# A change to a kernel

A Trainium2 kernel in raw Bass. Each change is traced through the code before it is run; then its result is given, and at the end why.

## The inputs

From the reference program:

~~~python
kernel_name = 'mk_vit_tower_d2_tok_img768_r4_24424e'
~~~

The reference program's inputs, by name, type and shape:

~~~text
x: float32 [64, 3, 64, 64]
L0_tok_ln_gamma: float32 [3840]
L0_tok_ln_beta: float32 [3840]
L0_tok_w: float32 [3840, 192]
L0_tok_b: float32 [192]
L0_attn_w_qkv: float32 [192, 576]
L0_attn_b_qkv: float32 [576]
L0_attn_scale: float32 [12]
L0_attn_w_proj: float32 [192, 192]
L0_attn_b_proj: float32 [192]
L0_ffn_gumbel_weights: float32 [3]
L0_ffn_n1l_g: float32 [192]
L0_ffn_n1l_b: float32 [192]
L0_ffn_n1s_g: float32 [192]
L0_ffn_n1s_b: float32 [192]
L0_ffn_w_qkv: float32 [192, 576]
L0_ffn_w_proj: float32 [192, 192]
L0_ffn_b_proj: float32 [192]
L0_ffn_n2l_g: float32 [192]
L0_ffn_n2l_b: float32 [192]
L0_ffn_n2s_g: float32 [192]
L0_ffn_n2s_b: float32 [192]
L0_ffn_w_fc1: float32 [192, 768]
L0_ffn_b_fc1: float32 [768]
L0_ffn_w_fc2: float32 [768, 192]
L0_ffn_b_fc2: float32 [192]
L1_attn_W_attn: float32 [576, 192]
L1_attn_W_out: float32 [192, 192]
L1_attn_lambda_q1: float32 [8]
L1_attn_lambda_k1: float32 [8]
L1_attn_lambda_q2: float32 [8]
L1_attn_lambda_k2: float32 [8]
L1_ffn_Wg: float32 [192, 4]
L1_ffn_bg: float32 [4]
L1_ffn_We: float32 [4, 192, 8]
L1_ffn_be: float32 [4, 8]
L1_ffn_W1: float32 [4, 8, 192, 768]
L1_ffn_b1: float32 [4, 8, 768]
L1_ffn_W2: float32 [4, 8, 768, 192]
L1_ffn_b2: float32 [4, 8, 192]
~~~

## The kernel

This version passes the check below. Parts that the changes do not touch are left out, as marked.

~~~python
from contextlib import ExitStack
import numpy as np
import concourse.bass as bass
from concourse import mybir
from concourse.alu_op_type import AluOpType as ALU
ACT = mybir.ActivationFunctionType
F32 = mybir.dt.float32
U32 = mybir.dt.uint32
I32 = mybir.dt.int32
AX_X = mybir.AxisListType.X
P = 128
B, NCH, IMG, PATCH = 64, 3, 64, 16
SIDE = IMG // PATCH
NTOK = SIDE * SIDE
TOK = B * NTOK
T = TOK // P
TB = P // NTOK
QUAD = 32
QB = QUAD // NTOK
D = 192
HC = D // 2
H, HH, HD = 12, 6, 16
HALF = TOK // 2
IB = B // 2
HID = 768
MC = HID // P
NSH = 5
NF = NCH * ((PATCH + 2) ** 2 - 4)
FC, FP = 8, NF // 8
NPATCH = PATCH * PATCH * NSH * NCH
KEEP = (D, D // 2, D // 3)
G, E, KG, KE = 4, 8, 2, 4
NE = G * E
EPS_LN, EPS_GATE = 1e-5, 1e-6
LAMBDA_INIT = 0.8 - 0.6 * float(np.exp(-0.3 * 12))
KSEL = KG * KE
SLOTS = TOK + P
META = 1 + NE
ROWN = D + META
GROUPS = ((0, 4), (4, 8))
NEG = -1.0e30
def tower_order():
    def attn(L, lo, hi):
        return [("av", L, s) for s in range(lo, hi)]
    def last(lo, hi):
        return [("D", "D", s) for s in range(lo, hi)]
    return (
        [("tok", "T", 0), ("ln", "A", 0), ("xT", "A", 0), ("tok", "T", 1), ("qk", "A", 0), ("ln", "A", 1), ("V", "A", 0),
         ("front", "A", 0), ("xT", "A", 1), ("qk", "A", 1), ("V", "A", 1), ("gumbel", "B", 0), ("back", "A", 0)]
        + attn("A", 0, 2) + [("front", "A", 1)] + attn("A", 2, 3) + [("back", "A", 1)] + attn("A", 3, 7)
        + [("ln", "z", 0)] + attn("A", 7, 8) + [("ln", "B", 0)] + attn("A", 8, 9) + [("xT", "B", 0), ("qk", "B", 0)]
        + attn("A", 9, T + 3) + [("V", "B", 0), ("front", "B", 0), ("ln", "z", 1), ("ln", "B", 1), ("back", "B", 0), ("xT", "B", 1), ("qk", "B", 1)]
        + attn("B", 0, 2) + [("V", "B", 1), ("front", "B", 1)] + attn("B", 2, 3) + [("back", "B", 1)] + attn("B", 3, 7)
        + [("ln", "M", 0)] + attn("B", 7, 8) + [("lambda", "D", 0)] + attn("B", 8, 9) + [("xT", "M", 0), ("fc1", "M", 0)]
# ... lines 55 to 57 left out
def pixel_layout():
    order = [(c, i, j) for c in range(NCH) for i in range(-1, PATCH + 1) for j in range(-1, PATCH + 1)
             if not (i in (-1, PATCH) and j in (-1, PATCH))]
    moves = [(0, 0), (0, -1), (0, 1), (-1, 0), (1, 0)]
    rows = np.full((NSH, NF), -1, np.int64)
    for f, (c, i, j) in enumerate(order):
        for v, (di, dj) in enumerate(moves):
            pi, pj = i - di, j - dj
            if 0 <= pi < PATCH and 0 <= pj < PATCH:
                rows[v, f] = (pi * PATCH + pj) * NSH * NCH + v * NCH + c
    return order, rows
def repeat(ap, axis, n):
    ap = ap.unsqueeze(axis)
    shape = list(ap.shape)
    shape[axis] = n
    return ap.broadcast_to(shape)
def vit_tower(nc, a, out):
    ctx = ExitStack()
    with ctx:
        def sb(name, shape, dtype=F32):
            return ctx.enter_context(nc.sbuf_tensor(name, shape, dtype))
        dispatch = nc.dram_tensor("dispatch", (NE * SLOTS, ROWN), F32, kind="Internal").ap()
        summed = nc.dram_tensor("summed", (TOK + P, D), F32, kind="Internal").ap()
        sems = {}
        def sem(name):
            if name not in sems:
                sems[name] = ctx.enter_context(nc.semaphore(name))
            return sems[name]
        ident = sb("ident", [P, P])
        ones = sb("ones", [P, P])
        blockmask = sb("blockmask", [P, QB])
        headmask = sb("headmask", [HC, HH])
        selfmask = sb("selfmask", [HC, NTOK])
        tri = sb("tri", [P, E * E])
        cnt = sb("cnt", [FP, FC])
        gamma5 = sb("gamma5", [FP, NSH, FC])
        beta5 = sb("beta5", [FP, NSH, FC])
        minus_half = sb("minus_half", [P, T])
        rows_sb = sb("rows_sb", [1, 2048])
        cols_sb = sb("cols_sb", [HC, 24])
        b1_sb = sb("b1_sb", [P, MC])
        gum = sb("gum", [P, 5])
        lamv = sb("lamv", [P, 4, 8])
        lam = sb("lam", [P, 8])
        headfac = sb("headfac", [P, 2, H])
        wab = sb("wab", [HC, 2 * 2 * 3 * D])
        weights = {L: wab[:, n * 6 * D:(n + 1) * 6 * D].rearrange("p (k n) -> p k n", k=2) for n, L in enumerate("AB")}
        weights["D"] = sb("wqkvD", [HC, 2, 3 * D])
        wout = {L: sb(f"wout{L}", [HC, 2, D]) for L in "ABDS"}
        w1 = sb("w1", [HC, 2, HID])
        w2 = sb("w2", [P, MC, D])
        w2small = sb("w2small", [P, MC * sum(KEEP)])
        w2s = [w2small[:, MC * sum(KEEP[:i]):MC * sum(KEEP[:i + 1])].rearrange("p (m n) -> p m n", m=MC) for i in range(3)]
        mo_w1 = [w1, wab[:, 0:2 * HID].rearrange("p (k m) -> p k m", k=2)]
        mo_w2 = [w2, w2small[:, 0:MC * D].rearrange("p (m d) -> p m d", m=MC)]
        mo_b1 = [sb(f"mo_b1{u}", [P, MC]) for u in range(2)]
        slot1 = sb("slot1", [P, NE])
        prefix = sb("prefix", [P, P])
        steps = sb("steps", [P, T - 1])
        slots_u = sb("slots_u", [P, T, KSEL], U32)
        starts = sb("starts", [P, NE + 1], I32)
        counts = sb("counts", [P, NE], I32)
# ... lines 120 to 125 left out
        v_space = sb("v_space", [P, T * D + FC])
        V = v_space[:, 0:T * D].rearrange("p (t d) -> p t d", t=T)
        xT = sb("xT", [HC, 2, TOK])
        osb = sb("osb", [P, 2, D])
        oT = sb("oT", [HC, 2, 2, P])
        stats = sb("stats", [P, T, 6])
        mv = sb("mv", [P, T, 2])
        rstd = sb("rstd", [P, T])
        numbers = sb("numbers", [P, T + 1])
        tokst = sb("tokst", [P, T, 4])
        tmpt = sb("tmpt", [P, 2, D])
        colsum = sb("colsum", [P, D])
        cbias = sb("cbias", [P, D])
        smx = sb("smx", [HC, 2, IB])
        ssum = sb("ssum", [HC, 2, IB])
        srec = sb("srec", [HC, 2, IB])
        arena = sb("arena", [P, 24320])
        at = [0]
        def view(parts, n):
            v = arena[0:parts, at[0]:at[0] + n]
            at[0] += n
            return v
        xf = view(FP, FC * TOK).rearrange("p (c t) -> p c t", c=FC)
        xsq = view(FP, FC * TOK).rearrange("p (c t) -> p c t", c=FC)
        w5 = view(FP, NSH * FC * D).rearrange("p (c v n) -> p c v n", c=FC, v=NSH)
        weff = v_space[0:FP, :].rearrange("p (c n) -> p c n", c=FC)
        foldsum = z[0:FP, 0, :]
        betasum = z[0:FP, 1:1 + NSH, :]
        betaprod = xn[0:FP, 0:NSH, :]
        at[0] = 0
        qbd = [view(HC, IB * HC).rearrange("p (b h i) -> p b h i", b=IB, h=HH) for _ in range(4)]
        prob = view(HC, 2 * B * NTOK).rearrange("p (f n x) -> p f n x", f=2, n=2)
        ptbd = [view(P, H * QUAD).rearrange("p (h b i) -> p h b i", h=H, b=QB) for _ in range(2)]
        qk = view(HC, 4 * TOK).rearrange("p (o n x) -> p o n x", o=4, n=2)
        at[0] = 0
        qkD = view(P, T * 2 * D).rearrange("p (t n) -> p t n", t=T)
        prodS = [view(P, H * H * HD) for _ in range(2)]
        prodV = [view(P, H * H * HD) for _ in range(2)]
        scD = [view(P, 2 * H * H) for _ in range(3)]
        mxD = [view(P, 2 * H) for _ in range(3)]
        peff = [view(P, H * H) for _ in range(2)]
        oD = [view(P, D) for _ in range(2)]
        at[0] = 0
        hT_large = view(P, MC * HALF).rearrange("p (m t) -> p m t", m=MC)
        at[0] = 3072 + 4 * 2304 + 3 * 288 + 3 * 24 + 2 * 144 + 2 * 192
        hT = [view(P, MC * HALF).rearrange("p (m t) -> p m t", m=MC) for _ in range(3)] + [hT_large]
        at[0] = 3072 + 4 * 2304 + 3 * 288 + 3 * 24 + 2 * 144 + 2 * 192
        cmpa = view(P, 4 * NE * E)
        cmpb = view(P, 4 * NE * E)
        gwork = view(P, 2 * 4 * (G + NE) + 4 * (1 + G))
        lgG = view(P, 4 * G).rearrange("p (r e) -> p r e", e=G)
        lgE = view(P, 4 * NE).rearrange("p (r e) -> p r e", e=E)
        sel = view(P, T * NE).rearrange("p (t e) -> p t e", t=T)
        earlier = view(P, (T + 1) * NE).rearrange("p (t e) -> p t e", t=T + 1)
        key = view(P, 4 * NE).rearrange("p (t e) -> p t e", t=4)
        top8 = view(P, T * KSEL).rearrange("p (t k) -> p t k", t=T)
        tiles_f = view(P, 3 * NE).rearrange("p (a e) -> p a e", a=3)
        tilecmp = view(P, NE * (T - 1)).rearrange("p (e k) -> p e k", e=NE)
        cT = view(NE, T * P).rearrange("p (t x) -> p t x", t=T)
        y = view(P, T * D).rearrange("p (t d) -> p t d", t=T)
        xrow = view(P, T * ROWN).rearrange("p (t n) -> p t n", t=T)
        padrow = view(P, ROWN)
        assert at[0] <= 24320
        at[0] = 0
        mo_hT = view(P, MC * P).rearrange("p (m t) -> p m t", m=MC)
        mo_x = view(P, ROWN)
        mo_xT = view(HC, 2 * P).rearrange("p (k t) -> p k t", k=2)
        mo_meta = view(P, 2 * META)
        mo_res = view(P, D)
        gparts = {}
        gat = 0
        for which, r_, n_ in (("G", 4, G), ("E", 4 * G, E)):
            for part, size in (("sel", r_ * n_), ("d", r_ * n_), ("mx", r_)):
                v = gwork[:, gat:gat + size]
                gparts[which, part] = v.rearrange("p (r e) -> p r e", e=n_) if part != "mx" else v
                gat += size
        def gview(which, part):
            return gparts[which, part]
        bank = [ctx.enter_context(nc.psum_tensor(f"bank{i}", [P, 512], F32)) for i in range(8)]
# ... lines 205 to 207 left out
        def use(b, *key):
            uses[key] = (b, used[b])
            used[b] += 1
        def claim(*key):
            b, k = uses[key]
            if k:
                nc.tensor.wait_ge(free[b], k)
            return bank[b]
        def filled(eng, *key):
            b, k = uses[key]
            eng.wait_ge(full[b], k + 1)
            return bank[b]
        def was_read(eng, *key):
            b, k = uses[key]
            eng.wait_ge(free[b], k + 1)
        def full_of(*key):
            return full[uses[key][0]]
        def free_of(*key):
            return free[uses[key][0]]
        ORDER = tower_order()
        def plan(step, L, n):
# ... lines 229 to 232 left out
            elif step == "xT":
                for k in range(2):
                    use(2 + k, L, "xT", n, k)
            elif step == "qk":
                for o in range(4):
                    use(4 + o % 2, L, "qk", n, o)
            elif step == "V":
                for t in tiles:
# ... lines 241 to 254 left out
            elif step == "fc1":
                for i in (3,) if n == 0 else (2, 1, 0):
                    for m in range(MC):
                        use(2 + m, "fc1", i, m)
            elif step == "fc2":
                for t in tiles:
                    use(t % 2, "fc2", t)
            elif step == "qkv":
                for t in tiles:
                    use(4 + t % 2, L, "qk", t)
                    use(t % 2, L, "V", t)
            elif step == "D":
# ... lines 267 to 284 left out
        def load(eng, lot, dst, src):
            lots[lot] = lots.get(lot, 0) + 16
            eng.dma_start(dst, src).then_inc(sem(f"in_{lot}"), 16)
        LOT = {"const": 16 * 12, "A": 16 * 2, "B": 16 * 2, "D": 16 * 2, "mlp": 16 * 2, "small": 16 * 7,
               "route": 16 * 2}
        def loaded(eng, lot):
            eng.wait_ge(sem(f"in_{lot}"), LOT[lot])
        halves = "(k p) n -> p k n"
        MAXT = KSEL * T + NE
        ACC0 = 16
        def load_expert(eng, u, e):
            one = bass.ds(e, 1)
            eng.dma_start(mo_w1[u][:], a["moe_w1"][one].rearrange("o (k p) n -> p (o k) n", p=HC)).then_inc(sem(f"in_expert{u}"), 16)
            eng.dma_start(mo_w2[u][:], a["moe_w2"][one].rearrange("o (m p) n -> p (o m) n", p=P)).then_inc(sem(f"in_expert{u}"), 16)
            eng.dma_start(mo_b1[u][:], a["moe_b1"][one].rearrange("o p m -> p (o m)")).then_inc(sem(f"in_expert{u}"), 16)
# ... lines 300 to 358 left out
        ROW = {"tokb": 0, "bqkvA": D, "boutA": 4 * D, "boutB": 5 * D, "b2": 6 * D, "route": 7 * D,
               "boutS": 7 * D + 64, "b2S": 8 * D + 64}
        COL = {"bqkA": 0, "n1l": 4, "n1s": 8, "n2l": 12, "n2s": 16, "scaleA": 20}
        def row(name, n=D):
            return rows_sb[0:1, ROW[name]:ROW[name] + n]
        @block.gpsimd
        def _(pool):
            step = [0]
            def link(ins):
                step[0] += 1
                ins.then_inc(sem("pool_step"), 1)
                pool.wait_ge(sem("pool_step"), step[0])
# ... lines 371 to 374 left out
            def fold_sums():
                loaded(pool, "const")
                for c in range(FC):
                    pool.wait_ge(sem(f"in_pixels{c}"), 32)
                    link(tt(out=betaprod if c else betasum, in0=w5[:, c], in1=repeat(beta5[:, :, c], 2, D), op=ALU.mult))
                    if c:
                        link(tt(out=betasum, in0=betasum, in1=betaprod, op=ALU.add))
                    pool.wait_ge(sem("weff"), c + 1)
                    ins = tt(out=foldsum, in0=foldsum, in1=weff[:, c, 0:D], op=ALU.add) if c else nc.gpsimd.tensor_copy(foldsum, weff[:, c, 0:D])
                    if c < FC - 1:
                        link(ins)
                ins.then_inc(sem("fold_summed"), 1)
            def tok_rstd(n):
                s = slice(4 * n, 4 * n + 4)
                pool.wait_ge(sem("tokvar"), n + 1)
                nc.gpsimd.tensor_tensor(out=tokst[:, s, 3:4].rearrange("p t o -> p (t o)"), in0=tokst[:, s, 2:3].rearrange("p t o -> p (t o)"), in1=minus_half[:, s],
                                        op=ALU.pow).then_inc(sem("tokrstd"), 1)
            def gumbel():
# ... lines 393 to 397 left out
                def times(dst, src, g, p0, p1):
                    link(nc.gpsimd.tensor_scalar(out=dst, in0=src, scalar1=gum[p0:p1, g:g + 1], scalar2=None, op0=ALU.mult))
# ... lines 400 to 406 left out
                for i in range(3):
                    nc.gpsimd.tensor_scalar(out=w2s[i][:], in0=w2[:, :, 0:KEEP[i]], scalar1=gum[:, i:i + 1], scalar2=None, op0=ALU.mult).then_inc(sem("small_weights"), 1)
            ln = [0]
            def ln_rstd(t0, t1):
                s = slice(t0, t1)
                ln[0] += 1
                pool.wait_ge(sem("ln_stats"), ln[0])
                link(nc.gpsimd.tensor_scalar(out=rstd[:, s], in0=mv[:, s, 1:2].rearrange("p t o -> p (t o)"), scalar1=EPS_LN, scalar2=None, op0=ALU.add))
                nc.gpsimd.tensor_tensor(out=rstd[:, s], in0=rstd[:, s], in1=minus_half[:, s], op=ALU.pow).then_inc(sem("ln_rstd"), 1)
            def weigh(t):
                pool.wait_ge(sem("D_probs"), t + 1)
                was_read(pool, "D", "V", t)
                if t >= 2:
                    pool.wait_ge(sem("D_rows"), t - 1)
                p = peff[t % 2].rearrange("p (a b) -> p a b", a=H)
                v = V[:, t, :].rearrange("p (b x) -> p x b", x=HD)
                nc.gpsimd.tensor_tensor(out=prodV[t % 2].rearrange("p (a x b) -> p a x b", a=H, x=HD), in0=repeat(p, 2, HD), in1=repeat(v, 1, H), op=ALU.mult).then_inc(sem("D_weighed"), 1)
            def scatter(g):
                if g == 0:
                    was_read(pool, "fc2", T - 1)
                    link(nc.gpsimd.memset(padrow, 0.0))
                    nc.gpsimd.tensor_copy(padrow[:, D:D + 1], numbers[:, T:T + 1]).then_inc(sem("pad_ready"), 1)
                    nc.gpsimd.tensor_copy(xrow[:, :, D:D + 1], numbers[:, 0:T].unsqueeze(2)).then_inc(sem("pad_ready"), 1)
                    pool.wait_ge(sem("pad_ready"), 2)
                pool.wait_ge(sem("slots_ready"), g + 1)
                for t in range(*GROUPS[g]):
                    for k in range(KSEL):
                        pool.indirect_dma_start(out=dispatch, out_offset=bass.IndirectOffsetOnAxis(ap=slots_u[:, t, k:k + 1], axis=0),
                                                in_=xrow[:, t, :], in_offset=None).then_inc(sem("dispatched"), 16)
            fold_sums()
            for step_name, L, n in ORDER:
# ... lines 438 to 453 left out
            pool.indirect_dma_start(out=summed, out_offset=bass.IndirectOffsetOnAxis(ap=number_u[:, 0:1], axis=0),
                                    in_=padrow[:, 0:D], in_offset=None, compute_op=ALU.add).then_inc(sem("accumulated"), 16)
            with pool.Fori(0, total) as i:
                pool.wait_ge(free[0], i + (moe_base[0] + 1))
                pool.sem_inc(sem("adding"), 1)
                pool.indirect_dma_start(out=summed, out_offset=bass.IndirectOffsetOnAxis(ap=number_u[:, 0:1], axis=0),
                                        in_=mo_res, in_offset=None, compute_op=ALU.add).then_inc(sem("accumulated"), 16)
        @block.scalar
        def _(act):
# ... lines 463 to 465 left out
            AFFINE = {"A": None, "B": (COL["n1l"], COL["n1s"]), "M": (COL["n2l"], COL["n2s"]), "D": None}
            def transposed(L, n):
                for k in range(2):
                    ps = filled(act, L, "xT", n, k)
                    dst = xT[:, k, n * HALF:(n + 1) * HALF]
                    if AFFINE[L]:
                        c = AFFINE[L][n] + k
                        ins = nc.scalar.activation(dst, ps[0:HC, :], ACT.Identity, scale=cols_sb[:, c:c + 1], bias=cols_sb[:, c + 2:c + 3])
                    else:
                        ins = nc.scalar.activation(dst, ps[0:HC, :], ACT.Copy)
                    ins.then_inc(free_of(L, "xT", n, k), 1)
            def route(g, t0, t1):
                for t in range(t0, t1):
                    ps = filled(act, "R", "xT", t)
                    nc.scalar.activation(xT[:, :, t * P:(t + 1) * P], ps[0:HC, 0:2 * P].rearrange("p (k x) -> p k x", k=2), ACT.Copy).then_inc(free_of("R", "xT", t), 1)
                act.wait_ge(sem("gate_shifted"), 2 * g + 1)
                nc.scalar.activation(gview("G", "d"), gview("G", "d"), ACT.Exp).then_inc(sem("gate_exp"), 1)
                act.wait_ge(sem("gate_shifted"), 2 * g + 2)
                nc.scalar.activation(gview("E", "d"), gview("E", "d"), ACT.Exp).then_inc(sem("gate_exp"), 1)
            def store_qk(L, n):
                for o in range(4):
                    ps = filled(act, L, "qk", n, o)
                    if L == "A":
                        ins = nc.scalar.activation(qk[:, o, n, :], ps[0:HC, :], ACT.Identity, bias=cols_sb[:, COL["bqkA"] + o:COL["bqkA"] + o + 1])
                    else:
                        ins = nc.scalar.activation(qk[:, o, n, :], ps[0:HC, :], ACT.Copy)
                    ins.then_inc(free_of(L, "qk", n, o), 1)
            def store_v(L, n):
                for t in range(4 * n, 4 * n + 4):
                    ps = filled(act, L, "V", t)
                    nc.scalar.activation(V[:, t, :], ps[:, 0:D], ACT.Copy).then_inc(free_of(L, "V", t), 1)
            def exps(L, n):
                for f in range(2):
                    if L == "A":
                        act.wait_ge(sem("A_shifted"), 2 * n + f + 1)
                    else:
                        was_read(act, L, "score", n, f)
                    p = prob[:, f, n, :]
                    nc.scalar.activation(p, p, ACT.Exp, scale={"A": 1.0, "B": HD ** -0.5}[L]).then_inc(sem(f"{L}_exp"), 1)
            def attend(L, t):
                if 0 <= t - 1 < T:
                    ps = filled(act, L, "AV", t - 1)
                    if t - 1 >= 2:
                        act.wait_ge(full_of(L, "oT", t - 3), uses[L, "oT", t - 3][1] + 1)
                    nc.scalar.activation(osb[:, (t - 1) % 2, :], ps[:, 0:D], ACT.Copy).then_inc(free_of(L, "AV", t - 1), 1)
                if 0 <= t - 2 < T:
                    ps = filled(act, L, "oT", t - 2)
                    if t - 2 >= 2:
                        act.wait_ge(full_of(L, "proj", t - 4), uses[L, "proj", t - 4][1] + 1)
                    nc.scalar.activation(oT[:, t % 2, :, :].rearrange("p k x -> p (k x)"), ps[0:HC, 0:2 * P], ACT.Copy).then_inc(free_of(L, "oT", t - 2), 1)
            def hidden(n):
                for i in (3,) if n == 0 else (2, 1, 0):
                    for m in range(MC):
                        ps = filled(act, "fc1", i, m)
                        nc.scalar.activation(hT[i][:, m, :], ps[:, :], ACT.Gelu, bias=b1_sb[:, m:m + 1]).then_inc(free_of("fc1", i, m), 1)
            def store_qkv(n):
                for t in range(4 * n, 4 * n + 4):
                    ps = filled(act, "D", "qk", t)
                    nc.scalar.activation(qkD[:, t, :], ps[:, 0:2 * D], ACT.Copy).then_inc(free_of("D", "qk", t), 1)
                    ps = filled(act, "D", "V", t)
                    nc.scalar.activation(V[:, t, :], ps[:, 0:D], ACT.Copy).then_inc(free_of("D", "V", t), 1)
            def attend_heads(t):
                if t < T:
                    act.wait_ge(sem("D_shifted"), t + 1)
                    nc.scalar.activation(scD[t % 3], scD[t % 3], ACT.Exp, scale=(HD // 2) ** -0.5).then_inc(sem("D_exp"), 1)
                if 0 <= t - 3 < T:
                    q = t - 3
                    ps = filled(act, "D", "oT", q)
                    if q >= 2:
                        act.wait_ge(full_of("D", "proj", q - 2), uses["D", "proj", q - 2][1] + 1)
                    nc.scalar.activation(oT[:, q % 2, :, :].rearrange("p k x -> p (k x)"), ps[0:HC, 0:2 * P], ACT.Copy).then_inc(free_of("D", "oT", q), 1)
# ... lines 537 to 560 left out
            def expert(u, e, reload):
# ... lines 562 to 566 left out
                with act.Fori(first, end) as i:
                    act.wait_ge(full[0], i + moe_base[0])
                    for m in range(MC):
                        act.wait_ge(full[2 + m], i + (moe_base[2 + m] + 1))
                        nc.scalar.activation(mo_hT[:, m, :], bank[2 + m][:, 0:P], ACT.Gelu, bias=mo_b1[u][:, m:m + 1]).then_inc(free[2 + m], 1)
# ... lines 572 to 574 left out
            with act.Fori(0, NE // 2 - 1) as pair:
                for u in range(2):
                    expert(u, pair * 2 + u, True)
            for u in range(2):
                expert(u, NE - 2 + u, False)
        @block.vector
        def _(dve):
            step = [0]
            def link(ins):
                step[0] += 1
                ins.then_inc(sem("dve_step"), 1)
                dve.wait_ge(sem("dve_step"), step[0])
# ... lines 587 to 589 left out
            for c in range(FC):
                dve.wait_ge(sem(f"in_pixels{c}"), 32)
                link(ts(out=weff[:, c, 0:D], in0=w5[:, c, 0, :], scalar1=gamma5[:, 0, c:c + 1], scalar2=None, op0=ALU.mult))
                for v in range(1, NSH):
                    ins = stt(out=weff[:, c, 0:D], in0=w5[:, c, v, :], scalar=gamma5[:, v, c:c + 1], in1=weff[:, c, 0:D], op0=ALU.mult, op1=ALU.add)
# ... lines 595 to 597 left out
            def tokenize(n):
# ... lines 599 to 609 left out
                link(tt(out=tokst[:, s, 2:3], in0=tokst[:, s, 1:2], in1=tokst[:, s, 2:3], op=ALU.subtract))
                ts(out=tokst[:, s, 2:3], in0=tokst[:, s, 2:3], scalar1=EPS_LN, scalar2=None, op0=ALU.add).then_inc(sem("tokvar"), 1)
                dve.wait_ge(sem("tokrstd"), n + 1)
                link(ts(out=tokst[:, s, 3:4], in0=tokst[:, s, 3:4], scalar1=-1.0, scalar2=None, op0=ALU.mult))
                for t in range(4 * n, 4 * n + 5):
                    if t < 4 * n + 4:
# ... lines 616 to 618 left out
                        q = t - 1
                        was_read(dve, "tok", q)
                        link(stt(out=h[:, q, :], in0=tmpt[:, q % 2, :], scalar=tokst[:, q, 3:4], in1=cbias[:], op0=ALU.mult, op1=ALU.add))
            ln = [0]
            def ln_stats(src, t0, t1):
                for t in range(t0, t1):
                    ins = nc.vector.bn_stats(out=stats[:, t, :], in_=src[:, t, :])
                link(ins)
                for t in range(t0, t1):
                    ins = nc.vector.bn_aggr(out=mv[:, t, :], in_=stats[:, t, :])
                ins.then_inc(sem("ln_stats"), 1)
                ln[0] += 1
                dve.wait_ge(sem("ln_rstd"), ln[0])
            STREAMS = {"A": (h, xn), "z": (h, z), "B": (z, xn), "M": (z, xn), "D": (h, xn)}
            def layernorm(L, n):
                src, dst = STREAMS[L]
                if L == "z":
                    was_read(dve, "A", "proj", 4 * n + 2)
                    was_read(dve, "A", "proj", 4 * n + 3)
                elif L == "B":
                    dve.wait_ge(sem("normed_z"), 4 * n + 4)
                elif L == "M":
                    was_read(dve, "B", "proj", 4 * n + 2)
                    was_read(dve, "B", "proj", 4 * n + 3)
                ln_stats(src, 4 * n, 4 * n + 4)
                for t in range(4 * n, 4 * n + 4):
                    ts(out=dst[:, t, :], in0=src[:, t, :], scalar1=mv[:, t, 0:1], scalar2=rstd[:, t:t + 1],
                       op0=ALU.subtract, op1=ALU.mult).then_inc(sem(f"normed_{L}"), 1)
            def spread(L, n, f):
                was_read(dve, L, "qk", n, f)
                for hh in range(HH):
                    ins = ts(out=qbd[2 * n + f][:, :, hh, :], in0=qk[:, f, n, :].rearrange("p (b i) -> p b i", i=NTOK),
                             scalar1=headmask[:, hh:hh + 1], scalar2=None, op0=ALU.mult)
                ins.then_inc(sem(f"{L}_spread"), 1)
            def softmax_front(L, n, f):
                ps = filled(dve, L, "score", n, f)
                sc = ps[0:HC, :].rearrange("p (b j) -> p b j", j=NTOK)
                p = prob[:, f, n, :].rearrange("p (b j) -> p b j", j=NTOK)
                if L == "A":
                    stt(out=p, in0=sc, scalar=cols_sb[:, COL["scaleA"] + f:COL["scaleA"] + f + 1], in1=repeat(selfmask[:], 1, IB), op0=ALU.mult, op1=ALU.add).then_inc(free_of(L, "score", n, f), 1)
                    was_read(dve, L, "score", n, f)
                    sc = p
                link(nc.vector.reduce_max(smx[:, f, :], sc, AX_X))
                tt(out=p, in0=sc, in1=repeat(smx[:, f, :], 2, NTOK), op=ALU.subtract).then_inc(sem("A_shifted") if L == "A" else free_of(L, "score", n, f), 1)
            def softmax_back(L, n, f):
                p = prob[:, f, n, :].rearrange("p (b j) -> p b j", j=NTOK)
                dve.wait_ge(sem(f"{L}_exp"), 2 * n + f + 1)
                link(nc.vector.reduce_sum(ssum[:, f, :], p, AX_X))
                link(nc.vector.reciprocal(srec[:, f, :], ssum[:, f, :]))
                tt(out=p, in0=p, in1=repeat(srec[:, f, :], 2, NTOK), op=ALU.mult).then_inc(sem(f"{L}_probs"), 1)
            def attend(L, t):
                res = {"A": h, "B": z}[L]
                if t < T:
                    ps = filled(dve, L, "PT", t)
                    if t >= 2:
                        dve.wait_ge(full_of(L, "AV", t - 2), uses[L, "AV", t - 2][1] + 1)
                    src = ps[:, 0:D].rearrange("p (h i) -> p h i", i=NTOK)
                    tt(out=ptbd[t % 2], in0=repeat(src, 2, QB),
                       in1=repeat(repeat(blockmask[:], 1, H), 3, NTOK), op=ALU.mult).then_inc(free_of(L, "PT", t), 1)
                if t >= 3:
                    ps = filled(dve, L, "proj", t - 3)
                    tt(out=res[:, t - 3, :], in0=ps[:, 0:D], in1=res[:, t - 3, :], op=ALU.add).then_inc(free_of(L, "proj", t - 3), 1)
            def add_ffn(n):
                for t in range(4 * n, 4 * n + 5):
                    if t < 4 * n + 4:
                        ps = filled(dve, "fc2", t)
                        tt(out=z[:, t, :], in0=ps[:, 0:D], in1=z[:, t, :], op=ALU.add).then_inc(free_of("fc2", t), 1)
                    if t > 4 * n:
                        q = t - 1
                        was_read(dve, "fc2", q)
                        ins = tt(out=h[:, q, :], in0=z[:, q, :], in1=h[:, q, :], op=ALU.add)
                link(ins)
            def find_lambda():
# ... lines 692 to 699 left out
                link(tt(out=lam[:, 4:5], in0=lam[:, 3:4], in1=lam[:, 2:3], op=ALU.subtract))
                link(ts(out=lam[:, 5:6], in0=lam[:, 4:5], scalar1=LAMBDA_INIT, scalar2=None, op0=ALU.subtract))
                link(ts(out=lam[:, 7:8], in0=lam[:, 5:6], scalar1=1.0 - LAMBDA_INIT, scalar2=None, op0=ALU.mult))
                link(nc.vector.memset(headfac[:], 1.0))
                link(ts(out=headfac[:, 1, :], in0=headfac[:, 1, :], scalar1=lam[:, 7:8], scalar2=None, op0=ALU.mult))
                link(ts(out=headfac[:, 0, :], in0=headfac[:, 0, :], scalar1=1.0 - LAMBDA_INIT, scalar2=None, op0=ALU.mult))
            def top_gates(which, lg, R, n, k, order):
                a4 = cmpa[:, 0:R * n * n].rearrange("p (r a b) -> p r a b", a=n, b=n)
# ... lines 708 to 715 left out
                link(nc.vector.reduce_sum(chosen, a4, AX_X))
                link(ts(out=chosen, in0=chosen, scalar1=float(k), scalar2=None, op0=ALU.is_lt))
                link(nc.vector.reduce_max(mx, lg, AX_X))
                tt(out=d, in0=lg, in1=repeat(mx, 2, n), op=ALU.subtract).then_inc(sem("gate_shifted"), 1)
# ... lines 720 to 725 left out
            def route(g, t0, t1):
                R = t1 - t0
# ... lines 728 to 760 left out
                link(ins)
                ts(out=slots_u[:, t0:t1, :], in0=top8[:, t0:t1, :], scalar1=1.0, scalar2=None, op0=ALU.subtract).then_inc(sem("slots_ready"), 1)
                for t in range(t0, t1):
                    ps = filled(dve, "cT", t)
# ... lines 765 to 796 left out
                    nc.vector.reduce_sum(oD[q % 2], prodV[q % 2].rearrange("p (y x) -> p y x", x=H), AX_X).then_inc(sem("D_rows"), 1)
# ... lines 798 to 831 left out
            link(nc.vector.reduce_sum(tiles_f[:, 1, :], tilecmp, AX_X))
            link(ts(out=tiles_f[:, 1, :], in0=tiles_f[:, 1, :], scalar1=1.0, scalar2=None, op0=ALU.add))
            link(nc.vector.tensor_tensor_scan(out=tiles_f[:, 2, :], data0=ones[:, 0:NE], data1=tiles_f[:, 1, :], initial=0.0, op0=ALU.mult, op1=ALU.add))
            link(nc.vector.tensor_copy(starts[:, 1:NE + 1], tiles_f[:, 2, :]))
# ... lines 836 to 840 left out
            def take_rows(i):
                dve.wait_ge(full[1], i + (moe_base[1] + 1))
                nc.vector.tensor_copy(mo_xT.rearrange("p k t -> p (k t)"), bank[1][0:HC, 0:2 * P]).then_inc(free[1], 1)
                if not isinstance(i, int):
                    dve.wait_ge(free[0], i + (moe_base[0] - 1))
                nc.vector.tensor_copy(mo_meta[:, bass.ds(i % 2 * META, META)], mo_x[:, D:ROWN]).then_inc(sem("rows_free"), 1)
            take_rows(0)
            with dve.Fori(0, NE) as e:
                first = dve.value_load(starts[0:1, bass.ds(e, 1)], min_val=0, max_val=MAXT - 1)
                end = dve.value_load(starts[0:1, bass.ds(e + 1, 1)], min_val=1, max_val=MAXT)
                with dve.Fori(first, end) as i:
# ... lines 852 to 856 left out
                    dve.wait_ge(full[0], i + (moe_base[0] + 1))
                    ts(out=mo_res, in0=bank[0][:, 0:D], scalar1=mo_meta[:, bass.ds(meta + e + 1, 1)], scalar2=None, op0=ALU.mult).then_inc(free[0], 1)
        @block.tensor
        def _(pe):
            mm = nc.tensor.matmul
            pe.wait_ge(sem("ones_set"), 2)
            loaded(pe, "const")
            def tokenize():
                pe.wait_ge(sem("means_column"), 1)
                for c in range(FC):
                    pe.wait_ge(sem("weff"), c + 1)
                    for t in range(T):
                        ps = claim("tok", t) if c == 0 else bank[t]
                        mm(ps[:, 0:D + 1], xf[:, c, t * P:(t + 1) * P], weff[:, c, :], start=(c == 0), stop=(c == FC - 1))
                    if c == FC - 1:
                        pe.wait_ge(sem("fold_summed"), 1)
                        loaded(pe, "small")
                        for v in range(NSH):
                            mm(bank[0][:, 256:256 + D], ones[0:FP, :], betasum[:, v, :], start=False, stop=False, skip_group_check=True)
                        mm(bank[0][:, 256:256 + D], ones[0:1, :], row("tokb"), start=False, stop=True, skip_group_check=True)
                        mm(bank[1][:, 256:256 + D], ones[0:FP, :], foldsum, start=False, stop=True, skip_group_check=True)
                    pe.wait_ge(sem("squares"), c + 1)
                    for t in range(T):
                        ins = mm(bank[t][:, D + 1:D + 2], xsq[:, c, t * P:(t + 1) * P], cnt[:, c:c + 1], start=False, stop=(c == FC - 1), skip_group_check=True)
                        if c == FC - 1:
                            ins.then_inc(full_of("tok", t), 1)
            def transposes(L, n):
                for k in range(2):
                    ps = claim(L, "xT", n, k)
                    for j in range(4):
                        t = 4 * n + j
                        if k == 0:
                            pe.wait_ge(sem(f"normed_{L}"), t + 1)
                        ins = nc.tensor.transpose(ps[0:HC, j * P:(j + 1) * P], xn[:, t, k * HC:(k + 1) * HC], ident[:])
                    ins.then_inc(full_of(L, "xT", n, k), 1)
            def queries_keys(L, n):
                W = weights[L]
                loaded(pe, L)
                for k in range(2):
                    was_read(pe, L, "xT", n, k)
                for o in range(4):
                    ps = claim(L, "qk", n, o)
                    for k in range(2):
                        ins = mm(ps[0:HC, :], W[:, k, o * HC:(o + 1) * HC], xT[:, k, n * HALF:(n + 1) * HALF], start=(k == 0), stop=(k == 1))
                    ins.then_inc(full_of(L, "qk", n, o), 1)
            def values(L, n):
                W = weights[L]
                for t in range(4 * n, 4 * n + 4):
                    ps = claim(L, "V", t)
                    for k in range(2):
                        ins = mm(ps[:, 0:D], xT[:, k, t * P:(t + 1) * P], W[:, k, 2 * D:3 * D], start=(k == 0), stop=(k == 1 and L != "A"))
                    if L == "A":
                        ins = mm(ps[:, 0:D], ones[0:1, :], rows_sb[0:1, ROW["bqkvA"] + 2 * D:ROW["bqkvA"] + 3 * D], start=False, stop=True)
                    ins.then_inc(full_of(L, "V", t), 1)
            def scores(L, n):
                for f in range(2):
                    pe.wait_ge(sem(f"{L}_spread"), 2 * n + f + 1)
                    was_read(pe, L, "qk", n, 2 + f)
                    ps = claim(L, "score", n, f)
                    for b in range(IB):
                        ins = mm(ps[0:HC, b * NTOK:(b + 1) * NTOK], qbd[2 * n + f][:, b, :, :].rearrange("p h i -> p (h i)"),
                                 qk[:, 2 + f, n, b * NTOK:(b + 1) * NTOK], start=True, stop=True)
                    ins.then_inc(full_of(L, "score", n, f), 1)
            def attend(L, t):
                if t < T:
                    n = t // 4
                    pe.wait_ge(sem(f"{L}_probs"), 2 * n + 2)
                    ps = claim(L, "PT", t)
                    for f in range(2):
                        ins = nc.tensor.transpose(ps[:, f * HC:(f + 1) * HC], prob[:, f, n, (t % 4) * P:(t % 4 + 1) * P], ident[0:HC, 0:HC])
                    ins.then_inc(full_of(L, "PT", t), 1)
                if 0 <= t - 1 < T:
                    q = t - 1
                    was_read(pe, L, "PT", q)
                    was_read(pe, L, "V", q)
                    ps = claim(L, "AV", q)
                    for hh in range(H):
                        for r in range(0, P, QUAD):
                            ins = mm(ps[r:r + QUAD, hh * HD:(hh + 1) * HD], ptbd[q % 2][r:r + QUAD, hh, :, :].rearrange("p b i -> p (b i)"),
                                     V[r:r + QUAD, q, hh * HD:(hh + 1) * HD], start=True, stop=True)
                    ins.then_inc(full_of(L, "AV", q), 1)
                if 0 <= t - 2 < T:
                    q = t - 2
                    was_read(pe, L, "AV", q)
                    ps = claim(L, "oT", q)
                    for k in range(2):
                        ins = nc.tensor.transpose(ps[0:HC, k * P:(k + 1) * P], osb[:, q % 2, k * HC:(k + 1) * HC], ident[:])
                    ins.then_inc(full_of(L, "oT", q), 1)
                if 0 <= t - 3 < T:
                    q = t - 3
                    was_read(pe, L, "oT", q)
                    ps = claim(L, "proj", q)
                    wo = wout["S"] if L == "B" and q >= T // 2 else wout[L]
                    if L == "B" and q == T // 2:
                        pe.wait_ge(sem("small_weights"), 3)
                    for k in range(2):
                        mm(ps[:, 0:D], oT[:, q % 2, k, :], wo[:, k, :], start=(k == 0), stop=False)
                    mm(ps[:, 0:D], ones[0:1, :], row("boutA" if L == "A" else "boutB" if q < T // 2 else "boutS"), start=False, stop=True).then_inc(full_of(L, "proj", q), 1)
            def hidden(n):
                for k in range(2):
                    was_read(pe, "M", "xT", n, k)
                if n == 0:
                    loaded(pe, "mlp")
                    for m in range(MC):
                        ps = claim("fc1", 3, m)
                        for k in range(2):
                            ins = mm(ps[:, :], w1[:, k, m * P:(m + 1) * P], xT[:, k, 0:HALF], start=(k == 0), stop=(k == 1))
                        ins.then_inc(full_of("fc1", 3, m), 1)
                else:
                    for i, p0, p1, k in ((2, 0, KEEP[2], 0), (1, KEEP[2], KEEP[1], 0), (0, 0, HC, 1)):
                        for m in range(MC):
                            ps = claim("fc1", i, m)
                            mm(ps[:, :], w1[p0:p1, k, m * P:(m + 1) * P], xT[p0:p1, k, HALF:TOK], start=(i == 2), stop=True, skip_group_check=(i != 2)).then_inc(full_of("fc1", i, m), 1)
            def ffn_out(n):
                for t in range(4 * n, 4 * n + 4):
                    ps = claim("fc2", t)
                    col = slice((t % 4) * P, (t % 4 + 1) * P)
                    if n == 0:
                        for m in range(MC):
                            was_read(pe, "fc1", 3, m)
                            mm(ps[:, 0:D], hT[3][:, m, col], w2[:, m, :], start=(m == 0), stop=False)
                        mm(ps[:, 0:D], ones[0:1, :], row("b2"), start=False, stop=True).then_inc(full_of("fc2", t), 1)
                    else:
                        mm(ps[:, 0:D], ones[0:1, :], row("b2S"), start=True, stop=False)
                        for i in (2, 1, 0):
                            for m in range(MC):
                                was_read(pe, "fc1", i, m)
                                ins = mm(ps[:, 0:KEEP[i]], hT[i][:, m, col], w2s[i][:, m, :], start=False, stop=(i == 0 and m == MC - 1))
                        ins.then_inc(full_of("fc2", t), 1)
            def queries_keys_values(n):
                loaded(pe, "D")
                W = weights["D"]
                for k in range(2):
                    was_read(pe, "D", "xT", n, k)
                for t in range(4 * n, 4 * n + 4):
                    for name, c0, c1 in (("qk", 0, 2 * D), ("V", 2 * D, 3 * D)):
                        ps = claim("D", name, t)
                        for k in range(2):
                            ins = mm(ps[:, 0:c1 - c0], xT[:, k, t * P:(t + 1) * P], W[:, k, c0:c1], start=(k == 0), stop=(k == 1))
                        ins.then_inc(full_of("D", name, t), 1)
            def attend_heads(t):
                if 0 <= t - 3 < T:
                    q = t - 3
                    pe.wait_ge(sem("D_rows"), q + 1)
# ... lines 1001 to 1004 left out
                if 0 <= t - 4 < T:
# ... lines 1006 to 1008 left out
                    for k in range(2):
                        ins = mm(ps[:, 0:D], oT[:, q % 2, k, :], wout["D"][:, k, :], start=(k == 0), stop=(k == 1))
                    ins.then_inc(full_of("D", "proj", q), 1)
            def route(g, t0, t1):
# ... lines 1013 to 1018 left out
                for t in range(t0, t1):
                    was_read(pe, "R", "xT", t)
                    ps = claim("logit", t)
                    for k in range(2):
                        mm(ps[:, 0:G + NE], xT[:, k, t * P:(t + 1) * P], wr[:, k, :], start=(k == 0), stop=False)
                    mm(ps[:, 0:G + NE], ones[0:1, :], row("route", G + NE), start=False, stop=True).then_inc(full_of("logit", t), 1)
                pe.wait_ge(sem("chosen"), g + 1)
                ps = claim("place", g)
                mm(ps[:, 0:(t1 - t0) * NE], ones[:], earlier[:, t0:t1, :], start=True, stop=False)
                mm(ps[:, 0:(t1 - t0) * NE], prefix[:], sel[:, t0:t1, :], start=False, stop=True).then_inc(full_of("place", g), 1)
                for t in range(t0, t1):
                    ps = claim("cT", t)
                    nc.tensor.transpose(ps[0:NE, 0:P], xrow[:, t, D + 1:ROWN], ident[:]).then_inc(full_of("cT", t), 1)
                    was_read(pe, "cT", t)
                    ps = claim("y0", t)
                    mm(ps[:, 0:D], cT[:, t, :], b2all[:], start=True, stop=True).then_inc(full_of("y0", t), 1)
            for step_name, L, n in ORDER:
                if step_name == "tok" and n == 0:
                    tokenize()
                elif step_name == "xT":
                    transposes(L, n)
                elif step_name == "qk":
                    queries_keys(L, n)
                elif step_name == "V":
# ... lines 1043 to 1057 left out
            ps = claim("counts")
            mm(ps[:, 0:NE], ones[:], earlier[:, T, :], start=True, stop=True).then_inc(full_of("counts"), 1)
            def transpose_rows(i):
                pe.wait_ge(sem("rows_in"), i * 16 + 16)
                for k in range(2):
                    ins = nc.tensor.transpose(bank[1][0:HC, k * P:(k + 1) * P], mo_x[:, k * HC:(k + 1) * HC], ident[:])
                ins.then_inc(full[1], 1)
# ... lines 1065 to 1067 left out
            def expert(u, e):
# ... lines 1069 to 1073 left out
                with pe.Fori(first, end) as i:
                    pe.wait_ge(free[1], i + (moe_base[1] + 1))
                    for m in range(MC):
                        pe.wait_ge(free[2 + m], i + moe_base[2 + m])
                        for k in range(2):
                            ins = mm(bank[2 + m][:, 0:P], mo_w1[u][:, k, m * P:(m + 1) * P], mo_xT[:, k, :], start=(k == 0), stop=(k == 1))
                        ins.then_inc(full[2 + m], 1)
                    transpose_rows(i + 1)
                    pe.wait_ge(free[0], i + moe_base[0])
                    for m in range(MC):
                        pe.wait_ge(free[2 + m], i + (moe_base[2 + m] + 1))
                        ins = mm(bank[0][:, 0:D], mo_hT[:, m, :], mo_w2[u][:, m, :], start=(m == 0), stop=(m == MC - 1))
                    ins.then_inc(full[0], 1)
            with pe.Fori(0, NE // 2) as pair:
# ... lines 1088 to 1091 left out
def kernel(**inputs):
    import concourse.bacc as bacc
    from concourse.bass_utils import run_bass_kernel_spmd
    f32 = np.float32
    i = {k: np.asarray(v) for k, v in inputs.items()}
    order, rows = pixel_layout()
    padded = np.pad(i["x"], ((0, 0), (0, 0), (1, 1), (1, 1)))
    xf = np.empty((NF, B, SIDE, SIDE), f32)
    for f, (c, r, w) in enumerate(order):
        xf[f] = padded[:, c, r + 1:r + 1 + IMG:PATCH, w + 1:w + 1 + IMG:PATCH][:, :SIDE, :SIDE]
    xf = xf.reshape(FC, FP, TOK)
    def by_shift(a):
        a = np.concatenate([a, np.zeros((1,) + a.shape[1:], a.dtype)])
        return a[rows]
    w5 = by_shift(i["L0_tok_w"]).reshape(NSH, FC, FP, D).transpose(1, 2, 0, 3)
    arr = {
        "xf": xf, "w5": w5,
        "gamma5": by_shift(i["L0_tok_ln_gamma"]).reshape(NSH, FC, FP).transpose(2, 0, 1),
        "beta5": by_shift(i["L0_tok_ln_beta"]).reshape(NSH, FC, FP).transpose(2, 0, 1),
        "cnt": ((rows >= 0).sum(0) / NPATCH).astype(f32).reshape(FC, FP).T,
        "ident": np.eye(P, dtype=f32),
        "blockmask": (np.arange(P)[:, None] // NTOK % QB == np.arange(QB)[None, :]).astype(f32),
        "wqkvA": i["L0_attn_w_qkv"], "woutA": i["L0_attn_w_proj"],
        "wqkvB": i["L0_ffn_w_qkv"], "woutB": i["L0_ffn_w_proj"],
        "wqkvD": i["L1_attn_W_attn"].T, "woutD": i["L1_attn_W_out"].T,
        "gum": i["L0_ffn_gumbel_weights"].reshape(1, 3),
        "lamv": np.stack([i["L1_attn_lambda_q1"], i["L1_attn_lambda_k1"], i["L1_attn_lambda_q2"], i["L1_attn_lambda_k2"]])[None],
        "b1": i["L0_ffn_b_fc1"].reshape(MC, P).T, "w1": i["L0_ffn_w_fc1"], "w2": i["L0_ffn_w_fc2"],
        "wr": np.concatenate([i["L1_ffn_Wg"], i["L1_ffn_We"].transpose(1, 0, 2).reshape(D, NE)], 1),
        "moe_w1": i["L1_ffn_W1"].reshape(NE, D, HID), "moe_b1": i["L1_ffn_b1"].reshape(NE, MC, P).transpose(0, 2, 1),
        "moe_w2": i["L1_ffn_W2"].reshape(NE, HID, D), "moe_b2": i["L1_ffn_b2"].reshape(NE, D),
    }
    c = np.arange(HC)
    arr["headmask"] = (c[:, None] // HD == np.arange(HH)[None, :]).astype(f32)
    j = np.arange(NTOK)
    arr["selfmask"] = np.where((c % NTOK)[:, None] == j[None, :], np.where(j > 0, NEG, 0.0)[None, :], 0.0).astype(f32)
    arr["numbers"] = (np.arange(T + 1)[None, :] * P + np.arange(P)[:, None]).astype(f32)
    arr["slot1"] = np.tile((np.arange(NE) * SLOTS + 1.0).astype(f32)[None], (P, 1))
    arr["prefix"] = (np.arange(P)[:, None] < np.arange(P)[None, :]).astype(f32)
    arr["steps"] = np.tile((np.arange(1, T) * P).astype(f32)[None], (P, 1))
    arr["tri"] = np.tile((np.arange(E)[None, :] < np.arange(E)[:, None]).astype(f32).reshape(1, E * E), (P, 1))
    rowv = np.zeros((1, 2048), f32)
    pieces = [i["L0_tok_b"], i["L0_attn_b_qkv"], i["L0_attn_b_proj"], i["L0_ffn_b_proj"], i["L0_ffn_b_fc2"],
              i["L1_ffn_bg"], i["L1_ffn_be"].reshape(NE)]
    n = 0
    for p in pieces:
        rowv[0, n:n + p.size] = p
        n += p.size
    arr["rows"] = rowv
    colv = np.zeros((HC, 24), f32)
    colv[:, 0:4] = i["L0_attn_b_qkv"][:4 * HC].reshape(4, HC).T
    for at, name in ((4, "n1l"), (8, "n1s"), (12, "n2l"), (16, "n2s")):
        colv[:, at:at + 2] = i[f"L0_ffn_{name}_g"].reshape(2, HC).T
        colv[:, at + 2:at + 4] = i[f"L0_ffn_{name}_b"].reshape(2, HC).T
    colv[:, 20:22] = np.repeat(i["L0_attn_scale"], NTOK).reshape(2, HC).T
    arr["cols"] = colv
    nc = bacc.Bacc("TRN2", target_bir_lowering=False, num_devices=1)
    arrays = {f"in_{k}_dram": np.ascontiguousarray(v) for k, v in arr.items()}
    aps = {k: nc.dram_tensor(f"in_{k}_dram", arrays[f"in_{k}_dram"].shape, F32, kind="ExternalInput").ap() for k in arr}
    out = nc.dram_tensor("out_0_dram", (TOK, D), F32, kind="ExternalOutput").ap()
    vit_tower(nc, aps, out)
    r = run_bass_kernel_spmd(nc, [arrays], core_ids=[0])
    return r.results[0]["out_0_dram"].reshape(B, NTOK, D)
~~~

## The check

Each version is built for the chip and then run in the instruction-level simulator with its race detector on. The run must end, and the outputs must be finite and agree with the reference within bounds. A version can fail by a data race, a semaphore race, a deadlock, NaN or inf, wrong values, a read of memory that it has not written, or a refusal by the build. The simulator fills memory that was never written with NaN and refuses most reads of bytes that still belong to an earlier tile. The race detector takes semaphore waits and drains, with what follows from them, as order. Queue order serves between TensorE's matmuls and transposes, except in the row-tile case below; on another engine it does not order a compute instruction's write after an earlier compute instruction's read, whatever the distance. It also counts as data races, when nothing orders them, two engines on one PSUM bank and 32-partition quadrant, reads included; two matmuls from different row tiles of one tiling mode into one bank and quadrant; and two Pool instructions in which different Q7 cores both read or both write the same 16 partitions, the cores being counted from each operand's start partition. A wait on an engine's compute instruction covers its earlier compute instructions. Most reads of SBUF or PSUM bytes last written under another tensor's name are refused, padding included.

## Change 1, to the kernel above

~~~diff
--- before.py
+++ after.py
@@ -15,11 +15,12 @@
 TOK = B * NTOK
 T = TOK // P
 TB = P // NTOK
-QUAD = 32
-QB = QUAD // NTOK
 D = 192
 HC = D // 2
 H, HH, HD = 12, 6, 16
+QUAD = 32
+QB = QUAD // NTOK
+QH = QUAD // HD
 HALF = TOK // 2
 IB = B // 2
 HID = 768
@@ -86,7 +87,7 @@
         ident = sb("ident", [P, P])
         ones = sb("ones", [P, P])
         blockmask = sb("blockmask", [P, QB])
-        headmask = sb("headmask", [HC, HH])
+        headmask = sb("headmask", [HC, QH])
         selfmask = sb("selfmask", [HC, NTOK])
         tri = sb("tri", [P, E * E])
         cnt = sb("cnt", [FP, FC])
@@ -153,10 +154,12 @@
         betasum = z[0:FP, 1:1 + NSH, :]
         betaprod = xn[0:FP, 0:NSH, :]
         at[0] = 0
-        qbd = [view(HC, IB * HC).rearrange("p (b h i) -> p b h i", b=IB, h=HH) for _ in range(4)]
+        hT_large = view(P, MC * HALF).rearrange("p (m t) -> p m t", m=MC)
+        qbd = [view(HC, IB * QUAD).rearrange("p (b h i) -> p b h i", b=IB, h=QH) for _ in range(4)]
         prob = view(HC, 2 * B * NTOK).rearrange("p (f n x) -> p f n x", f=2, n=2)
         ptbd = [view(P, H * QUAD).rearrange("p (h b i) -> p h b i", h=H, b=QB) for _ in range(2)]
         qk = view(HC, 4 * TOK).rearrange("p (o n x) -> p o n x", o=4, n=2)
+        behind_attention = at[0]
         at[0] = 0
         qkD = view(P, T * 2 * D).rearrange("p (t n) -> p t n", t=T)
         prodS = [view(P, H * H * HD) for _ in range(2)]
@@ -166,10 +169,10 @@
         peff = [view(P, H * H) for _ in range(2)]
         oD = [view(P, D) for _ in range(2)]
         at[0] = 0
-        hT_large = view(P, MC * HALF).rearrange("p (m t) -> p m t", m=MC)
-        at[0] = 3072 + 4 * 2304 + 3 * 288 + 3 * 24 + 2 * 144 + 2 * 192
+        behind_heads = at[0]
+        at[0] = max(behind_heads, behind_attention)
         hT = [view(P, MC * HALF).rearrange("p (m t) -> p m t", m=MC) for _ in range(3)] + [hT_large]
-        at[0] = 3072 + 4 * 2304 + 3 * 288 + 3 * 24 + 2 * 144 + 2 * 192
+        at[0] = behind_heads
         cmpa = view(P, 4 * NE * E)
         cmpb = view(P, 4 * NE * E)
         gwork = view(P, 2 * 4 * (G + NE) + 4 * (1 + G))
@@ -646,7 +649,7 @@
                        op0=ALU.subtract, op1=ALU.mult).then_inc(sem(f"normed_{L}"), 1)
             def spread(L, n, f):
                 was_read(dve, L, "qk", n, f)
-                for hh in range(HH):
+                for hh in range(QH):
                     ins = ts(out=qbd[2 * n + f][:, :, hh, :], in0=qk[:, f, n, :].rearrange("p (b i) -> p b i", i=NTOK),
                              scalar1=headmask[:, hh:hh + 1], scalar2=None, op0=ALU.mult)
                 ins.then_inc(sem(f"{L}_spread"), 1)
@@ -914,8 +917,9 @@
                     was_read(pe, L, "qk", n, 2 + f)
                     ps = claim(L, "score", n, f)
                     for b in range(IB):
-                        ins = mm(ps[0:HC, b * NTOK:(b + 1) * NTOK], qbd[2 * n + f][:, b, :, :].rearrange("p h i -> p (h i)"),
-                                 qk[:, 2 + f, n, b * NTOK:(b + 1) * NTOK], start=True, stop=True)
+                        for r in range(0, HC, QUAD):
+                            ins = mm(ps[r:r + QUAD, b * NTOK:(b + 1) * NTOK], qbd[2 * n + f][r:r + QUAD, b, :, :].rearrange("p h i -> p (h i)"),
+                                     qk[r:r + QUAD, 2 + f, n, b * NTOK:(b + 1) * NTOK], start=True, stop=True)
                     ins.then_inc(full_of(L, "score", n, f), 1)
             def attend(L, t):
                 if t < T:
@@ -1122,7 +1126,7 @@
         "moe_w2": i["L1_ffn_W2"].reshape(NE, HID, D), "moe_b2": i["L1_ffn_b2"].reshape(NE, D),
     }
     c = np.arange(HC)
-    arr["headmask"] = (c[:, None] // HD == np.arange(HH)[None, :]).astype(f32)
+    arr["headmask"] = (c[:, None] // HD % QH == np.arange(QH)[None, :]).astype(f32)
     j = np.arange(NTOK)
     arr["selfmask"] = np.where((c % NTOK)[:, None] == j[None, :], np.where(j > 0, NEG, 0.0)[None, :], 0.0).astype(f32)
     arr["numbers"] = (np.arange(T + 1)[None, :] * P + np.arange(P)[:, None]).astype(f32)
~~~

### Trace

1. Hunks in order.
 - Constants: `QUAD`, `QB` moved below `HD`; new `QH = QUAD // HD` = 2.
 - `headmask` tile: [96, 6] becomes [96, 2].
 - Arena, attention part: `hT_large` is carved first, `qbd` shrinks to `IB * QUAD`, and `behind_attention` is recorded.
 - Arena, heads part: `behind_heads = at[0]`, `at[0] = max(behind_heads, behind_attention)` before `hT`, and `at[0] = behind_heads` before `cmpa`.
 - `spread`: the loop runs over `QH`.
 - `scores`: three 32-row matmuls per image `b`, on partitions r = 0, 32, 64 of the score bank.
 - Host `headmask`: `c // HD % QH`.

2. Constants and mask. `QH` needs `HD`, which is now defined above it. The host array is (96, 2), matching the tile. For c = 40, c // 16 = 2 and 2 % 2 = 0, so column 0 is 1. This closes.

3. `spread` fills `qbd[2n+f][:, :, hh, :]` for hh = 0, 1, which is all of IB * 2 * 16 = 1024 columns on 96 partitions. Each quadrant r then holds a block diagonal of its two heads. Every byte of `qbd` that `scores` reads is written first, since PE waits on `{L}_spread` and that increment sits on the last `ts`.

4. `scores`. For r = 32, the stationary operand is `qbd[...][32:64, b]` (K = 32, M = 32) and the moving operand is `qk[32:64, 2+f, n, ...]`. The output is `ps[32:64, ...]`. Output partition 32 + 16*hh + i is head 2 + hh, row i, the same place as head*16 + i in the old product. The dropped products were zeros. Values are the same.

5. Do the three row tiles collide? The Trainium skill's PSUM page makes two unordered TensorE writes from different row tiles of one tiling mode into one bank and quadrant an error. Here row tile r writes only quadrant r, so each quadrant has one row tile. The operands and output start at 0, 32 or 64, all legal tile positions. `start=True` clears bits over the bank and that quadrant only, and nothing accumulates across b, so a cleared bit loses nothing. The increment is on the last matmul, and matmuls complete in program order. This closes.

6. Attention part of the arena, in columns. `hT_large` 0..3072 (6 * 512); `qbd` four of 1024, up to 7168; `prob` 2048, up to 9216; `ptbd` 2 * 384, up to 9984; `qk` 4096, up to 14080. So `behind_attention` = 14080. Against the tokenizer, `xf` is 0..8192, `xsq` 8192..16384 and `w5` 16384..24064. `qk` now lies on `xsq`. Is that ordered? ACT writes `qk` after `filled(act, L, "qk", ...)`, whose matmuls follow every tokenizer matmul on PE. `qbd` writes follow through `was_read` of qk. This closes for the PE readers.

7. Heads part. After `behind_attention`, `at[0] = 0`. `qkD` is 0..3072; `prodS` 3072..5376 and 5376..7680; `prodV[0]` 7680..9984; `prodV[1]` 9984..12288; `scD` up to 13152; `mxD` 13224; `peff` 13512; `oD` 13896. The old constant 3072 + 4*2304 + 864 + 72 + 288 + 384 is also 13896.

8. What does `behind_heads` receive? The context line straight after `oD` is `at[0] = 0`, and it is unchanged; the removed line below it was `hT_large`. The next line is then `behind_heads = at[0]`. So `behind_heads` is 0, not 13896.

9. Consequences. `max(0, 14080)` = 14080, so the three `hT` views occupy 14080..23296, below 24320 and clear of the attention views. But `at[0] = behind_heads` puts the routing views at 0: `cmpa` 0..1024, `cmpb` 2048, `gwork` (288 + 20) 2356, `lgG` 2372, `lgE` 2500, `sel` 2756, `earlier` 3044, `key` 3172, `top8` 3236, `tiles_f` 3332, `tilecmp` 3556, `cT` 4580, `y` 6116, `xrow` 7916, `padrow` 8141. The assert passes, so the build does not object here. Formerly all of these began at 13896, beyond every D view.

10. Is the overlap with D's buffers ordered by some wait? `padrow` at 7916..8141 lies inside `prodV[0]`. In `scatter(0)` Pool waits only `was_read(pool, "fc2", T - 1)`, then issues `memset(padrow, 0.0)`. That wait suited the `hT` readers. Readers of `prodV[0]` are DVE's `reduce_sum(oD[q % 2], prodV[q % 2]...)`, which increments `D_rows`. `weigh(6)` fills `prodV[0]`, and `weigh(7)` waits `D_rows` >= t - 1 = 6, covering rows 0 to 5. DVE's read for q = 6 is therefore not covered by any printed Pool wait before the memset.

11. Could the hidden order rescue it? The tail of `tower_order` and Pool's dispatch loop are partly left out. If `scatter(0)` comes after `weigh(7)`, the race of step 10 stands. If it comes between weighs, a later even `weigh` overwrites `padrow`, and its memset meets an earlier `prodV[0]` read. Pool later reads `padrow` as the zero source, so it would be garbage too. Only an unseen Pool wait on `D_rows` or on a later stage would close the first case.

12. Other overlaps. The `xrow` number column of tile 0 is at 6116 + 192 = 6308, in `prodS[1]` (5376..7680). Pool writes it after the same fc2 wait, and D's score work uses those bytes. `cmpa` and `cmpb` of group 0 lie on `qkD` tiles 0 to 5, and `y` lies on `prodS`. If group 0 routes while tiles 4 to 7 are attended, as `GROUPS` suggests, values in `qkD` or `xrow` are destroyed as well. The lines filling `xrow[:, :, 0:D]` are left out.

13. The `mo_*` views at 0..1507 lie on `cmpa` and `cmpb`, which are dead by then as dispatch follows routing, so they add little.

14. Weighing. The quadrant-wise scores hold. The layout slip does not: routing storage shares columns with live D storage, and no printed Pool wait orders the write to `padrow` after DVE's read of `prodV[0]` for q = 6. The race against DVE's `prodV[0]` read is met first by the detector. Wrong values from overwritten rows come second. A data race is forecast.

Verdict before the run: it fails with a data race (chance of passing: 4 in 100).

### Result

The version failed with a data race.

~~~text
RaceCondition: Single-core race (core 0)
READ(arena) without proper synchronization with prior op WRITE(arena) which is Pool instruction #79, but this READ is only synchronized with Pool instructions through #78.
Prior Instruction I-414 :  PL Memset wait:S[bank1_free]>=23 out=[dt.float32@arena_set+7916:[[24320, 128], [1, 225]]] mode=Const constant=0  update:S[pool_step]++1
Current Instruction I-2119 : DVE TensorReduce wait:S[bank2_full]>=24 out=[dt.float32@arena_set+13512:[[24320, 128], [1, 192]]] in=[dt.float32@arena_set+7680:[[24320, 128], [12, 192], [1, 12]]] op=AluOpType.add axis=AxisListType.X  update:S[D_rows]++1
~~~

## Trying a fix

Steps 8 and 10 found this: `behind_heads` is 0, so `padrow`, Pool's memset at 7916 (225 columns), lies in `prodV[0]`, which the DVE reduce reads from 7680 into `oD[0]` at 13512. The repair must record 13896 before `at[0]` is reset, separating all routing views.

~~~diff
--- before.py
+++ after.py
@@ -169,5 +169,4 @@
         peff = [view(P, H * H) for _ in range(2)]
         oD = [view(P, D) for _ in range(2)]
-        at[0] = 0
         behind_heads = at[0]
         at[0] = max(behind_heads, behind_attention)
~~~

`behind_heads` becomes 13896, so routing spans 13896 to 22037, clear of every D view, and `padrow` starts at 21812. The three `hT` views keep 14080 to 23296, below 24320. Routing again overlaps `hT`, as before the change, behind the fc2 wait, and the last 184 columns of the finished `qk`. The remaining risk is a left-out line whose order relied on the old attention layout, or a fault in the quadrant scores; both look small. Chance of passing: 91 in 100.

The patched version passed the check.

The run bears out that starting the routing views beyond the heads views removes the fault; it does not show that this is the only way to order these accesses. It did not run on a chip. It does not prove single hunks, such as the quadrant-wise scores, which no run tested alone. The patch cures the fault by separate bytes, with no wait added. It gives up no part of the change and no overlap of engines.

## Why change 1 failed

The rule comes from the check: when two engines touch the same bytes and one of them writes, the two accesses must be ordered; here a read lacked order with the prior write. Before the change the literal 13896 kept every routing view beyond the heads views, so the memset needed no wait on the readers of the heads views. A chip would be exposed too: the Trainium skill's overview calls unsynchronized concurrent access to the same memory a real hazard, and the code lets the memset zero products before they are summed (not run).

The trace in hindsight. The trace found the real cause. Step 8 decided it, and step 10 named the reported pair. Steps 10 and 11 left the position of `scatter(0)` open, since `tower_order` is cut. The message has the memset as the prior access and the read synchronized only through the Pool instruction just before it, so the likely case is the product overwritten before it is read. Step 12's overlaps of `xrow`, `y`, `cmpa` and `cmpb` with heads views also rested partly on omitted lines; the patched version has none of them, as routing starts at 13896.

To carry over. When a literal arena offset is replaced by a saved cursor, evaluate the cursor at that exact line, resets included, and compare the views carved from it with those still live. An upper-bound assert does not notice a cursor that is too low.
